# A change to a kernel

A Trainium2 kernel in raw Bass for eight cores. Each change is traced through the code before it is run; then its result is given, and at the end why.

## The inputs

From the reference program:

~~~python
kernel_name = 'mk_seq_postln_d1_jaxref_1024_0634b2'
def setup_inputs(seed: int = 0):
    np.random.seed(seed)
    _w = jnp.asarray
    def _L0_attn_setup():
        import jax, jax.numpy as jnp
        import numpy as np
        B, S, E, H, D = (2, 2048, 1024, 16, 64)
        key = jax.random.key(seed)
        ks = jax.random.split(key, 9)
        sc = 0.02
        return {'x': jax.random.normal(ks[0], (B, S, E), dtype=jnp.float32), 'Wq': jax.random.normal(ks[1], (H, E, D), dtype=jnp.float32) * sc, 'bq': jax.random.normal(ks[2], (H, D), dtype=jnp.float32) * sc, 'Wk': jax.random.normal(ks[3], (H, E, D), dtype=jnp.float32) * sc, 'bk': jax.random.normal(ks[4], (H, D), dtype=jnp.float32) * sc, 'Wv': jax.random.normal(ks[5], (H, E, D), dtype=jnp.float32) * sc, 'bv': jax.random.normal(ks[6], (H, D), dtype=jnp.float32) * sc, 'Wo': jax.random.normal(ks[7], (E, E), dtype=jnp.float32) * sc, 'bo': jax.random.normal(ks[8], (E,), dtype=jnp.float32) * sc}
    _L0_attn_in = _L0_attn_setup()
    def _L0_ffn_setup():
        import jax, jax.numpy as jnp
        import numpy as np
        DIM = 1024
        HIDDEN = 3072
        SCALE = 1.0 / 127.0
        def _dequant(w_int, dtype):
            return w_int.astype(dtype) * jnp.asarray(SCALE, dtype)
        key = jax.random.key(seed)
        k_x, k_g, k_u, k_d = jax.random.split(key, 4)
        x = jax.random.normal(k_x, (4, 2048, DIM), dtype=jnp.float32)
        w_gate = jax.random.randint(k_g, (HIDDEN, DIM), -127, 128, dtype=jnp.int32)
        w_up = jax.random.randint(k_u, (HIDDEN, DIM), -127, 128, dtype=jnp.int32)
        w_down = jax.random.randint(k_d, (DIM, HIDDEN), -127, 128, dtype=jnp.int32)
        return {'x': x, 'w_gate': w_gate, 'w_up': w_up, 'w_down': w_down}
    _L0_ffn_in = _L0_ffn_setup()
    _d = {
        "L0_attn_x": _L0_attn_in["x"],
        "L0_attn_Wq": _L0_attn_in["Wq"],
        "L0_attn_bq": _L0_attn_in["bq"],
        "L0_attn_Wk": _L0_attn_in["Wk"],
        "L0_attn_bk": _L0_attn_in["bk"],
        "L0_attn_Wv": _L0_attn_in["Wv"],
        "L0_attn_bv": _L0_attn_in["bv"],
        "L0_attn_Wo": _L0_attn_in["Wo"],
        "L0_attn_bo": _L0_attn_in["bo"],
        "L0_ffn_w_gate": _L0_ffn_in["w_gate"],
        "L0_ffn_w_up": _L0_ffn_in["w_up"],
        "L0_ffn_w_down": _L0_ffn_in["w_down"],
    }
    _x0 = _d["L0_attn_x"]
    _d["L0_attn_x"] = jax.random.normal(jax.random.fold_in(jax.random.key(seed), 1), (4, 4096, 1024), dtype=_x0.dtype)
    del _x0
    return _d
~~~

## The kernel

This version passes the check below. Parts that the changes do not touch are left out, as marked.

~~~python
import numpy as np
import ml_dtypes
from contextlib import ExitStack
import concourse.bass as bass
import concourse.mybir as mybir
from concourse.bass_utils import run_bass_kernel_spmd
F32 = mybir.dt.float32
BF16 = mybir.dt.bfloat16
I32 = mybir.dt.int32
AF = mybir.ActivationFunctionType
ALU = mybir.AluOpType
SEQ, EMB, NHEAD, DHEAD, HID = 4096, 1024, 16, 64, 3072
NPAIR, NEC, NHC = 8, 8, 24
NQ = 2048
NTC = SEQ // 128
# ... lines 16 to 23 stand in the diff
class Plan:
    def __init__(self):
        self.tiles = []
        self.blocks = []
# ... lines 28 to 38 stand in the diff
                c = 8 * t
                own = [[(kc, 0, 512)] for kc in range(c + 1)]
                own += [[(c + 1, 0, 448), (c + 7, 448, 64)], [(c + 2, 0, 384), (c + 6, 384, 128)],
                        [(c + 3, 0, 320), (c + 5, 320, 192)], [(c + 4, 0, 256)]]
                first = len(self.tiles)
                for i, pieces in enumerate(own):
                    if i >= c:
                        self.masked[len(self.tiles)] = len(self.masked)
# ... lines 47 to 171 stand in the diff
            for qt in range(8 * half, 8 * half + 8):
                self._unit('Y', qt, 0)
                if qt % 8:
                    self.dve.append(('N', 16 + qt - 1))
                self._unit('Y', qt, 1)
                self.act.append(('R', 16 + qt))
            self.dve.append(('N', 16 + qt))
    def _new(self, *unit):
        self.unit_no[unit] = len(self.units)
        self.units.append(unit)
# ... lines 182 to 188 stand in the diff
def build():
    nc = bass.Bass("TRN2", target_bir_lowering=False)
    es = ExitStack()
    d = {}
    for name, shape, dt in [
        ('x', (8, 128, NEC, 512), F32), ('xq', (NQ, EMB), F32),
# ... lines 195 to 205 stand in the diff
    es.enter_context(nc.sbuf_tensor('arena', [128, 207 * KB], mybir.dt.uint8))
    def place(name, kb, shape, dt):
        return nc.alloc_sbuf_tensor_at(name, list(shape), dt, offset=SBUF0 + int(kb * KB))
    o_allT = place('o_allT', 0, [128, NPAIR, NQ], BF16)
    x1T = place('x1T', 0, [128, NEC, NQ], BF16)
    xT = place('xT', 32, [128, NEC, SEQ], BF16)
    x1 = place('x1', 32, [128, 16, EMB], BF16)
# ... lines 213 to 241 stand in the diff
    st = place('st', 206.78125, [128, 2, 2, 6], F32)
    mv = place('mv', 206.875, [128, 2, 2], F32)
    ln_sb = place('ln_sb', 206.90625, [128, 2, 1], F32)
# ... lines 245 to 254 stand in the diff
    ntile = len(plan.tiles)
    def sem(name):
# ... lines 257 to 263 stand in the diff
    sem_wv = [sem(f'sem_wv{i}') for i in range(2)]
    sem_wo = sem('sem_wo')
    sem_wgu = [sem(f'sem_wgu{i}') for i in range(4)]
    sem_wd = sem('sem_wd')
    sem_xq = [sem(f'sem_xq{i}') for i in range(2)]
    sem_unit = sem('sem_unit')
    sem_ev = sem('sem_ev')
# ... lines 271 to 279 stand in the diff
    sem_mv = sem('sem_mv')
    sem_ln = sem('sem_ln')
    sem_rs = sem('sem_rs')
    sem_n = sem('sem_n')
    sem_g = sem('sem_g')
    sem_u = sem('sem_u')
# ... lines 286 to 299 stand in the diff
                    sp.wait_ge(sem_unit, plan.done('V', 3, 15))
                else:
                    sp.wait_ge(sem_ev, plan.done('W', qt - 2, 1))
                sp.dma_start(xq_sb[:, qt % 2], d['xq'][qt * 128:(qt + 1) * 128]).then_inc(
                    sem_xq[qt % 2], 16)
            for j in range(16):
                sp.wait_ge(sem_n, 16 + j + 1)
                sp.dma_start(y[j * 128:(j + 1) * 128], y2[:, j % NY2]).then_inc(sem_y[j % NY2], 16)
            for i in range(NY2):
                sp.wait_ge(sem_y[i], 16 * (16 // NY2))
        @block.gpsimd
        def _(pool):
            def load_qk(p):
                if p >= 2:
                    pool.wait_ge(sem_unit, plan.done('K', p - 2, 7))
                    pool.wait_ge(sem_unit, plan.done('Q', p - 2, 3))
                pool.dma_start(wk_sb[:, p % 2], d['wk'][p]).then_inc(sem_wk[p % 2], 16)
                pool.dma_start(wq_sb[:, p % 2], d['wq'][p]).then_inc(sem_wq[p % 2], 16)
            def load_v(g):
                if g >= 2:
                    pool.wait_ge(sem_unit, plan.done('V', g - 2, 15))
                pool.dma_start(wv_sb[:, g % 2], d['wv'][g]).then_inc(sem_wv[g % 2], 16)
            def load_x(b):
                pool.dma_start(xT[:, :, b * 512:(b + 1) * 512], d['x'][b]).then_inc(sem_xin[b], 16)
            def add_bias(qt):
                pool.wait_ge(sem_xq[qt % 2], 16 * (qt // 2 + 1))
                pool.tensor_add(xq_sb[:, qt % 2], xq_sb[:, qt % 2], bo_sb[:]).then_inc(sem_xqb, 1)
            def load_gu(i):
                if i >= 4:
                    pool.wait_ge(sem_u, 2 * (i - 3))
# ... lines 330 to 340 stand in the diff
            for b in range(2, 8):
# ... lines 342 to 351 stand in the diff
            add_bias(1)
            pool.wait_ge(sem_unit, plan.done('K', 7, 7))
# ... lines 354 to 415 stand in the diff
                _, qt, half = unit
                if qt % 8 == 0 and half == 0:
                    pe.wait_ge(sem_h, 48 * (qt // 8 + 1))
                    pe.wait_ge(sem_wd, 16 * 6)
                for hc in range(NHC):
                    inst = pe.matmul(ps[:], hT[:, hslot(hc), (qt % 8) * 128:(qt % 8 + 1) * 128],
# ... lines 422 to 424 left out
            def scores(g):
                p, t, pieces, _, place = plan.tiles[g]
                if place == 0:
                    pe.wait_ge(sem_ev, plan.done('K', p, 2 * t + 1))
                    pe.wait_ge(sem_ev, plan.done('Q', p, t))
                if g >= 2:
                    pe.wait_ge(sem_exp, g - 1)
                for kc, c0, n in pieces:
                    for h in range(2):
                        r = slice(64 * h, 64 * h + 64)
                        inst = pe.matmul(ps_s[g % 2][:, h, c0:c0 + n],
                                         K2T[r, p % 2, kc * 128:(kc + 1) * 128],
# ... lines 437 to 480 stand in the diff
                q1 = (w // 48) * 1024 + half * 512
                if w < 2:
                    pe.wait_ge(sem_exp, ntile - 1 + w)
                if half == 0:
                    pe.wait_ge(sem_wgu[i % 4], 32 * (i // 4 + 1))
                if hc == 0:
                    pe.wait_ge(sem_ev, plan.done('T', q1 // 128 + 3))
                if w >= 2:
                    pe.wait_ge(sem_silu, w - 1)
                for ec in range(NEC):
                    inst = pe.matmul(bank[:, 0, :], wgb[:, i % 4, ec, :], x1T[:, ec, q1:q1 + 512],
                                     start=(ec == 0), stop=(ec == NEC - 1))
                inst.then_inc(sem_g, 1)
                if w >= 2:
                    pe.wait_ge(sem_h, w - 1)
                for ec in range(NEC):
# ... lines 497 to 537 stand in the diff
                    act.wait_ge(sem_mv, no + 1)
                    act.activation(ln_sb[:, no % 2], mv[:, no % 2, 1:2], AF.Ln,
                                   bias=eps_sb[:]).then_inc(sem_ln, 1)
                    act.wait_ge(sem_ln, no + 1)
# ... lines 542 to 550 left out
        def _(dve):
            def project(unit, ps):
                kind, a, i = unit
                if kind == 'K':
                    dve.tensor_scalar(K2T[:, a % 2, i * 512:(i + 1) * 512], ps[:],
                                      bk_sb[:, a:a + 1], None, ALU.add).then_inc(sem_ev, 1)
                elif kind == 'Q':
# ... lines 558 to 576 stand in the diff
                    dve.wait_ge(sem_bn, 2 * norm + 2)
                    dve.bn_aggr(mv[:, norm % 2, :], st[:, norm % 2]).then_inc(sem_mv, 1)
            def rows_out(unit, ps, no):
                _, qt, half = unit
                cols = slice(half * 512, (half + 1) * 512)
                if half == 0:
                    dve.wait_ge(sem_xqb, qt + 1)
                    if qt >= 2:
                        dve.wait_ge(sem_n, qt - 1)
                dve.tensor_add(y1[:, qt % 2, cols], ps[:], xq_sb[:, qt % 2, cols]).then_inc(sem_ev, 1)
                dve.wait_ge(sem_ev, no + 1)
                statistics(y1[:, qt % 2, cols], half, qt)
            def down(unit, ps, no):
                _, qt, half = unit
                cols = slice(half * 512, (half + 1) * 512)
                if half == 0 and qt >= NY2:
                    dve.wait_ge(sem_y[qt % NY2], 16 * (qt // NY2))
                dve.scalar_tensor_tensor(y2[:, qt % NY2, cols], ps[:], FS2, x1[:, qt, cols],
# ... lines 595 to 608 stand in the diff
                        dve.tensor_copy(x1T[:, :, qt * 128:(qt + 1) * 128],
                                        ps[:].bitcast(BF16).rearrange("p (e k) -> p e k", k=128)
                                        ).then_inc(sem_ev, 1)
                    elif unit[0] == 'Y':
# ... lines 613 to 615 left out
                elif what == 'M':
                    dve.wait_ge(sem_exp, no + 1)
                    for kc, c0, n in plan.tiles[no][2]:
                        part = PT[:, no % NSLOT, :, c0:c0 + 64]
                        inst = dve.tensor_mul(part, part,
# ... lines 621 to 633 stand in the diff
                        src, dst = y1[:, no % 2], x1[:, no]
                    else:
                        src = dst = y2[:, (no - 16) % NY2]
                    dve.tensor_scalar(dst, src, mv[:, no % 2, 0:1], rs[:, no % 2],
                                      ALU.subtract, ALU.mult).then_inc(sem_n, 1)
                else:
# ... lines 640 to 642 left out
                    if no == 48:
                        dve.wait_ge(sem_unit, plan.done('Y', 7, 1))
# ... lines 645 to 648 left out
def _prep_shared(inp):
    bf = ml_dtypes.bfloat16
# ... lines 651 to 654 left out
    bq = np.asarray(inp['L0_attn_bq'], np.float32)
    bk = np.asarray(inp['L0_attn_bk'], np.float32)
    bv = np.asarray(inp['L0_attn_bv'], np.float32)
    bo = np.asarray(inp['L0_attn_bo'], np.float32)
# ... lines 659 to 668 left out
    sh = {}
# ... lines 670 to 672 left out
    v1 = vfm.reshape(NEC, 128, EMB).transpose(1, 0, 2)
    sh['wv'] = np.ascontiguousarray(
        v1.reshape(128, NEC, 4, 256).transpose(2, 0, 1, 3))
    sh['wo'] = np.ascontiguousarray(Wo.reshape(NPAIR, 128, EMB).transpose(1, 0, 2))
# ... lines 677 to 693 stand in the diff
    return np.concatenate([np.arange(128 * c + 64 * r, 128 * c + 64 * r + 64) for c in range(NTC)])
def _key_order(r):
    own = np.arange(64 * r, 64 * r + 64)
    return np.concatenate([own, (own + 64) % 128])
def _mask(r):
    keys, rows = _key_order(r), np.arange(64 * r, 64 * r + 64)
    return np.ascontiguousarray((keys[:, None] <= rows[None, :]).astype(ml_dtypes.bfloat16))
def kernel(**inputs):
    inp = {k: np.asarray(v) for k, v in inputs.items()}
    x = np.asarray(inp['L0_attn_x'], np.float32)
    sh = _prep_shared(inp)
# ... lines 705 to 720 left out
~~~

## The check

Each version is built for the chip and then run in the instruction-level simulator with its race detector on. The run must end, and the outputs must be finite and agree with the reference within bounds. A version can fail by a data race, a semaphore race, a deadlock, NaN or inf, wrong values, a read of memory that it has not written, or a refusal by the build. The simulator fills memory that was never written with NaN and refuses most reads of bytes that still belong to an earlier tile. The race detector takes semaphore waits and drains, with what follows from them, as order. Queue order serves between TensorE's matmuls and transposes, except in the row-tile case below; on another engine it does not order a compute instruction's write after an earlier compute instruction's read, whatever the distance. It also counts as data races, when nothing orders them, two engines on one PSUM bank and 32-partition quadrant, reads included; two matmuls from different row tiles of one tiling mode into one bank and quadrant; and two Pool instructions in which different Q7 cores both read or both write the same 16 partitions, the cores being counted from each operand's start partition. A wait on an engine's compute instruction covers its earlier compute instructions. Most reads of SBUF or PSUM bytes last written under another tensor's name are refused, padding included.

## Change 1, to the kernel above

~~~diff
--- before.py
+++ after.py
@@ -16,8 +16,9 @@
 SCALE = 0.125
 FS2 = 1.0 / (127.0 * 127.0)
 EPS = 1e-5
-NSLOT = 8
+NSLOT = 7
 LAG = 3
+GAP = 1.5
 NY2 = 4
 SBUF0 = 16512
 KB = 1024
@@ -28,11 +29,10 @@
         self.block_tiles = []
         self.units = []
         self.unit_no = {}
+        self.row_units = []
         self.pe = []
         self.act = []
         self.dve = []
-        self.batches = []
-        self.batch_of = {}
         self.masked = {}
         for p in range(NPAIR):
             for t in range(4):
@@ -47,125 +47,112 @@
                     self.tiles.append((p, t, pieces, sum(x[2] for x in pieces), i))
                 self.blocks.append((p, t))
                 self.block_tiles.append(range(first, len(self.tiles)))
+        self._first_units()
         self._attention()
         self._network()
-    def _attention(self):
-        due = {}
-        for b, own in enumerate(self.block_tiles):
-            for i in range(0, len(own), 2):
-                group = list(own[i:i + 2])
-                n = len(self.batches)
-                self.batches.append((b, group))
-                self.batch_of.update(dict.fromkeys(group, n))
-                due.setdefault(min(group[-1] + LAG, len(self.tiles) - 1), []).append(n)
+    def _first_units(self):
         for i in range(8):
             self._unit('K', 0, i)
-            for g in range(2):
-                self._unit('V', g, 2 * i)
-                self._unit('V', g, 2 * i + 1)
+            self._unit('V', 0, 2 * i)
+            self._unit('V', 0, 2 * i + 1)
             if i % 2:
                 self._unit('Q', 0, i // 2)
-        steps, sums, held = [], [], None
-        norms = {}
-        for g, (p, t, _, _, place) in enumerate(self.tiles):
-            if t == 0 and place == 0:
-                steps = self._beside_pair(p)
-                in_pair = 0
-            self.pe.append(('S', g))
-            self.act.append(('X', g))
-            for qt in norms.get(g - 2, ()):
-                self.act.append(('R', qt))
-            for m in (g - 1, g) if g == len(self.tiles) - 1 else (g - 1,):
-                if m in self.masked:
-                    self.dve.append(('M', m))
-            for qt in norms.get(g - 3, ()):
-                self.dve.append(('N', qt))
-            for n in due.get(g, ()):
-                self.pe.append(('PV', n))
-                b, group = self.batches[n]
-                if group[-1] == self.block_tiles[b][-1]:
-                    self.dve.append(('D', b))
-                    sums.append((b, g))
-            in_pair += 1
-            if in_pair % 2 or in_pair == 68:
-                while True:
-                    waiting = sums and sums[0][1] < g
-                    between = not steps or steps[0][1][-1] == 0
-                    if waiting and between:
-                        self._unit('B', sums.pop(0)[0])
-                    elif not steps or (steps[0][0] > in_pair and not waiting):
-                        break
-                    if not steps or (between and steps[0][0] > in_pair):
-                        break
-                    _, (*unit, step) = steps.pop(0)
-                    if step == 0:
-                        held = self._new(*unit)
-                    self.pe.append(('U', held, step, step))
-                    if step == 7:
-                        self.dve.append(('E', held))
-                        if unit[0] == 'W' and unit[2] == 1:
-                            norms.setdefault(g, []).append(unit[1])
-        assert not steps
-        for g, some in norms.items():
-            last = len(self.tiles) - 1
-            if g + 2 > last:
-                self.act.extend(('R', qt) for qt in some)
-            if g + 3 > last:
-                self.dve.extend(('N', qt) for qt in some)
-        for b, _ in sums:
-            self._unit('B', b)
-    def _beside_pair(self, p):
-        def spread(units, first, last):
-            steps = [u + (i,) for u in units for i in range(8)]
-            return [(first + (last - first) * n // len(steps), s) for n, s in enumerate(steps)]
-        nxt = [('K', p + 1, i) for i in range(8)] + [('Q', p + 1, i) for i in range(4)]
-        g = p // 2 + 1
-        if p < 2:
-            return spread(nxt, 1, 66)
-        if p < 6 and p % 2 == 0:
-            return spread(nxt + [('V', g, i) for i in range(8)], 1, 66)
-        if p < 6:
-            return spread([('V', g, i) for i in range(8, 16)] + nxt, 1, 66)
-        if p == 6:
-            return spread(nxt[:4] + nxt[8:10], 1, 66)
-        def rows(qts, behind):
-            out = []
-            for qt in qts:
-                out += [('W', qt, 0), ('W', qt, 1)]
-                if qt >= behind:
-                    out.append(('T', qt - behind))
-            return out
-        pair = [('K', 7, i) for i in range(4, 8)] + [('Q', 7, i) for i in range(2, 4)]
-        return (spread(pair, 1, 14) + spread(rows(range(0, 4), 1), 14, 28) +
-                spread(rows(range(4, 8), 1), 28, 49) + spread(rows(range(8, 12), 1), 49, 67))
+            if 1 <= i <= 4:
+                self._unit('V', 1, i - 1)
+    def _attention(self):
+        slots = self._slots()
+        n = len(self.tiles)
+        steps = []
+        for k, (first, last) in enumerate(slots):
+            steps += [(first + (last - first) * e / 8, k, e) for e in range(8)]
+        norms, parts = {}, []
+        for g in range(n + LAG):
+            b4 = g - LAG
+            if b4 >= 0 and b4 < n - LAG:
+                self.pe.append(('PV', (b4, b4 % 2)))
+            if g < n:
+                self.pe.append(('S', g))
+                self.act.append(('X', g))
+                for qt in norms.pop(g - 2, ()):
+                    self.act.append(('R', qt))
+                    norms.setdefault(-g - 1, []).append(qt)
+                self._steps(steps, g + 0.5, norms, g)
+                if g - 1 in self.masked:
+                    self.dve.append(('M', g - 1))
+                if parts:
+                    self.dve.append(('B', parts.pop(0)))
+                for qt in norms.pop(-g, ()):
+                    self.dve.append(('N', qt))
+                if b4 >= 0:
+                    if b4 < n - LAG:
+                        self.pe.append(('PV', (b4, 1 - b4 % 2)))
+                    self._block_end(b4, parts)
+                self._steps(steps, g + 1, norms, g)
+        self.dve.append(('M', n - 1))
+        self._steps(steps, 2 * n, norms, n - 1)
+        for some in norms.values():
+            self.act.extend(('R', qt) for qt in some if ('R', qt) not in self.act)
+            self.dve.extend(('N', qt) for qt in some)
+        for qt in range(4):
+            self._unit('T', qt)
+        for g in range(n - LAG, n):
+            self.pe.append(('PV', (g, g % 2)))
+            self._unit('T', 4 + g - (n - LAG))
+            self.pe.append(('PV', (g, 1 - g % 2)))
+            self._block_end(g, parts)
+        self._unit('T', 7)
+    def _block_end(self, g, parts):
+        p, t, _, _, _ = self.tiles[g]
+        b = 4 * p + t
+        if g == self.block_tiles[b][-1]:
+            self.dve.append(('D', b))
+            parts.extend((b, i) for i in range(4))
+            if b == len(self.blocks) - 1:
+                self.dve.extend(('B', x) for x in parts)
+    def _steps(self, steps, now, norms, g):
+        while steps and steps[0][0] < now:
+            _, k, e = steps.pop(0)
+            self.pe.append(('R', (k, e)))
+            if e == 7 and k:
+                no = self.row_units[k - 1]
+                self.dve.append(('E', no))
+                if self.units[no][0] == 'W' and self.units[no][2] == 1:
+                    norms.setdefault(g, []).append(self.units[no][1])
+    def _slots(self):
+        def kq(p):
+            return [('K', p, 0), ('K', p, 1), ('Q', p, 0), ('K', p, 2), ('K', p, 3), ('Q', p, 1),
+                    ('K', p, 4), ('K', p, 5), ('Q', p, 2), ('K', p, 6), ('K', p, 7), ('Q', p, 3)]
+        def v(g, first, last):
+            return [('V', g, i) for i in range(first, last)]
+        beside = [(0, 68, kq(1) + v(1, 4, 10)), (68, 136, v(1, 10, 16) + kq(2)),
+                  (136, 204, kq(3) + v(2, 0, 6)), (204, 272, v(2, 6, 12) + kq(4)),
+                  (272, 340, v(2, 12, 16) + kq(5) + v(3, 0, 2)), (340, 408, v(3, 2, 8) + kq(6)),
+                  (408, 440, v(3, 8, 16)), (440, 476, kq(7)[:9]), (476, 490, kq(7)[9:]),
+                  (492, 540, [('W', qt, half) for qt in range(8) for half in range(2)])]
+        slots = []
+        for first, last, units in beside:
+            each = (last - first) / len(units)
+            for i, unit in enumerate(units):
+                self.row_units.append(self._new(*unit))
+                slots.append((first + each * i, first + each * (i + 1) - GAP))
+        slots.append((last, last + 1))
+        return slots
     def _network(self):
         def waves(*ws):
             for w in ws:
                 self.pe.append(('G', w))
                 self.act.append(('G', w))
                 self.dve.append(('H', w))
-        def project(*qts):
-            for qt in qts:
-                self._unit('W', qt, 0)
-                self._unit('W', qt, 1)
-        def stats(*norms):
-            self.act.extend(('R', n) for n in norms)
-            self.dve.extend(('N', n) for n in norms)
-        def transpose(*qts):
-            for qt in qts:
-                self._unit('T', qt)
         waves(0, 1, 2)
-        project(12)
-        transpose(11)
-        project(13)
-        stats(12, 13)
-        waves(3, 4)
-        transpose(12, 13)
-        project(14, 15)
-        stats(14, 15)
-        waves(5, 6)
-        transpose(14, 15)
-        waves(*range(7, 48))
+        for qt in range(8, 16):
+            self._unit('W', qt, 0)
+            self._unit('W', qt, 1)
+            self.act.append(('R', qt))
+            waves(2 * qt - 13)
+            self.dve.append(('N', qt))
+            waves(2 * qt - 12)
+            self._unit('T', qt)
+        waves(*range(19, 48))
         for half in range(2):
             if half:
                 waves(*range(48, 96))
@@ -182,7 +169,7 @@
         return self.unit_no[unit]
     def _unit(self, *unit):
         u = self._new(*unit)
-        self.pe.append(('U', u, 0, 7))
+        self.pe.append(('U', u))
         self.dve.append(('E', u))
     def done(self, *unit):
         return self.unit_no[unit] + 1
@@ -195,11 +182,10 @@
         ('wq', (NPAIR, 128, NEC, 128), F32), ('wk', (NPAIR, 128, NEC, 128), F32),
         ('wv', (4, 128, NEC, 256), F32), ('wo', (128, NPAIR, EMB), F32),
         ('bq', (128, NPAIR), F32), ('bk', (128, NPAIR), F32),
-        ('bo', (128, EMB), F32), ('bv', (128, EMB), F32),
+        ('bo', (128, EMB), F32), ('bv', (128, 4, 256), F32),
         ('wg', (NHC, 128, NEC, 128), I32), ('wu', (NHC, 128, NEC, 128), I32),
         ('wd', (128, NHC, EMB), I32),
         ('mk', (128, 64), BF16), ('ident', (128, 128), BF16),
-        ('ones_col', (128, 32), BF16), ('pick', (128, 128), BF16),
     ]:
         d[name] = nc.dram_tensor(name, list(shape), dt, kind="ExternalInput").ap()
     y = nc.dram_tensor('y', [NQ, EMB], F32, kind="ExternalOutput").ap()
@@ -213,29 +199,25 @@
     y2 = place('y2', 64, [128, NY2, EMB], F32)
     wgb = place('wgb', 80, [128, 4, NEC, 128], BF16)
     wub = place('wub', 88, [128, 4, NEC, 128], BF16)
-    V2 = place('V2', 96, [128, 2, NTC, 256], BF16)
+    V2 = place('V2', 96, [128, 2, NTC, 2, 3, 64], BF16)
     wo_sb = place('wo_sb', 96, [128, NPAIR, EMB], BF16)
     hT = place('hT', 96, [128, NHC, 1024], BF16)
-    K2T = place('K2T', 128, [128, 2, SEQ], BF16)
-    Q2T = place('Q2T', 144, [128, 2, NQ], BF16)
+    K2T = place('K2T', 144, [128, 2, SEQ], BF16)
+    y1 = place('y1', 144, [128, 2, EMB], F32)
     wd_sb = place('wd_sb', 144, [128, NHC, EMB], BF16)
-    wq_sb = place('wq_sb', 152, [128, 2, NEC, 128], BF16)
-    wk_sb = place('wk_sb', 156, [128, 2, NEC, 128], BF16)
-    wv_sb = place('wv_sb', 160, [128, 2, NEC, 256], BF16)
-    xq_sb = place('xq_sb', 160, [128, 2, EMB], F32)
-    PT = place('PT', 168, [128, NSLOT, 2, 512], BF16)
-    y1 = place('y1', 184, [128, 2, EMB], F32)
-    bv_sb = place('bv_sb', 192, [128, EMB], F32)
+    Q2T = place('Q2T', 160, [128, 2, NQ], BF16)
+    bo_sb = place('bo_sb', 160, [128, EMB], F32)
+    wq_sb = place('wq_sb', 168, [128, 2, NEC, 128], BF16)
+    wk_sb = place('wk_sb', 172, [128, 2, NEC, 128], BF16)
+    wv_sb = place('wv_sb', 176, [128, 2, NEC, 256], BF16)
+    xq_sb = place('xq_sb', 176, [128, 2, EMB], F32)
+    PT = place('PT', 184, [128, NSLOT, 2, 512], BF16)
     gs = place('gs', 192, [128, 2, 512], BF16)
-    bo_sb = place('bo_sb', 196, [128, EMB], F32)
-    o_sb = place('o_sb', 200, [128, 512], F32)
+    o_sb = place('o_sb', 198, [128, 2, 512], F32)
     rb_sb = place('rb_sb', 202, [128, 512], F32)
-    den_sb = place('den_sb', 204, [128, 512], BF16)
-    zeros = place('zeros', 205, [128, 512], BF16)
-    pick_sb = place('pick_sb', 206, [128, 128], BF16)
-    ident = place('ident_sb', 206.25, [128, 128], BF16)
-    mask_sb = place('mask_sb', 206.5, [128, 64], BF16)
-    onescol = place('onescol', 206.625, [128, 32], BF16)
+    bv_sb = place('bv_sb', 204, [128, 2, 256], F32)
+    ident = place('ident_sb', 206, [128, 128], BF16)
+    mask_sb = place('mask_sb', 206.25, [128, 64], BF16)
     bq_sb = place('bq_sb', 206.6875, [128, NPAIR], F32)
     bk_sb = place('bk_sb', 206.71875, [128, NPAIR], F32)
     eps_sb = place('eps_sb', 206.75, [128, 1], F32)
@@ -245,10 +227,9 @@
     rs = place('rs', 206.9375, [128, 2, 1], F32)
     ps_s = [es.enter_context(nc.psum_tensor(f'ps_s{i}', [128, 2, 512], F32)) for i in range(2)]
     ps_u = [es.enter_context(nc.psum_tensor(f'ps_u{i}', [128, 512], F32)) for i in range(2)]
-    ps_o = es.enter_context(nc.psum_tensor('ps_o', [128, 512], F32))
-    ps_den = es.enter_context(nc.psum_tensor('ps_den', [128, 512], F32))
-    def own(ec, qt):
-        return xT[:, ec, qt * 1024:(qt + 1) * 1024].rearrange("p (c k) -> p c k", k=128)[:, :, 0:64]
+    ps_o = es.enter_context(nc.psum_tensor('ps_o', [128, 2, 512], F32))
+    def own(ec, qt, part):
+        return xT[part, ec, qt * 1024:(qt + 1) * 1024].rearrange("p (c k) -> p c k", k=128)[:, :, 0:64]
     def hslot(hc):
         return (hc + 8) % NHC
     plan = Plan()
@@ -257,7 +238,8 @@
         return es.enter_context(nc.semaphore(name))
     sem_const = sem('sem_const')
     sem_bo = sem('sem_bo')
-    sem_zero = sem('sem_zero')
+    sem_bv = [sem(f'sem_bv{i}') for i in range(2)]
+    sem_set = sem('sem_set')
     sem_xin = [sem(f'sem_xin{i}') for i in range(8)]
     sem_wk = [sem(f'sem_wk{i}') for i in range(2)]
     sem_wq = [sem(f'sem_wq{i}') for i in range(2)]
@@ -271,9 +253,12 @@
     sem_s = sem('sem_s')
     sem_exp = sem('sem_exp')
     sem_mask = sem('sem_mask')
+    sem_half = sem('sem_half')
     sem_pv = sem('sem_pv')
-    sem_den = sem('sem_den')
+    sem_low = sem('sem_low')
     sem_o = sem('sem_o')
+    sem_sum = sem('sem_sum')
+    sem_rb = sem('sem_rb')
     sem_on = sem('sem_on')
     sem_xqb = sem('sem_xqb')
     sem_bn = sem('sem_bn')
@@ -286,14 +271,18 @@
     sem_silu = sem('sem_silu')
     sem_h = sem('sem_h')
     sem_y = [sem(f'sem_y{i}') for i in range(NY2)]
-    consts = [('bq', bq_sb), ('bk', bk_sb), ('bv', bv_sb), ('mk', mask_sb), ('pick', pick_sb),
-              ('ones_col', onescol), ('ident', ident)]
+    consts = [('bq', bq_sb), ('bk', bk_sb), ('mk', mask_sb),
+              ('ident', ident)]
     with nc.Block() as block:
         @block.sync
         def _(sp):
             for name, dst in consts:
                 sp.dma_start(dst[:], d[name]).then_inc(sem_const, 16)
-            sp.wait_ge(sem_xin[7], 16)
+            sp.dma_start(bv_sb[:], d['bv'][:, 0:2]).then_inc(sem_const, 16)
+            for g in range(2, 4):
+                sp.wait_ge(sem_ev, plan.done('V', g - 2, 15))
+                sp.dma_start(bv_sb[:, g % 2], d['bv'][:, g]).then_inc(sem_bv[g % 2], 16)
+            sp.wait_ge(sem_s, plan.block_tiles[4 * 6 + 3][-1] + 1)
             sp.dma_start(bo_sb[:], d['bo']).then_inc(sem_bo, 16)
             for qt in range(16):
                 if qt < 2:
@@ -330,11 +319,11 @@
                 hc = i % NHC
                 pool.dma_start(wgb[:, i % 4], d['wg'][hc]).then_inc(sem_wgu[i % 4], 16)
                 pool.dma_start(wub[:, i % 4], d['wu'][hc]).then_inc(sem_wgu[i % 4], 16)
-            pool.memset(zeros[:], 0.0).then_inc(sem_zero, 1)
-            pool.memset(eps_sb[:], EPS).then_inc(sem_zero, 1)
             pool.dma_start(wk_sb[:, 0], d['wk'][0]).then_inc(sem_wk[0], 16)
             load_x(0)
             load_v(0)
+            pool.memset(V2[:, :, :, :, 1, :], 1.0).then_inc(sem_set, 1)
+            pool.memset(eps_sb[:], EPS).then_inc(sem_set, 1)
             load_x(1)
             load_v(1)
             pool.dma_start(wq_sb[:, 0], d['wq'][0]).then_inc(sem_wq[0], 16)
@@ -342,10 +331,12 @@
                 load_x(b)
             load_qk(1)
             load_v(2)
+            load_qk(2)
+            load_qk(3)
             load_v(3)
-            for p in range(2, NPAIR):
+            for p in range(4, NPAIR):
                 load_qk(p)
-            pool.wait_ge(sem_pv, plan.batch_of[plan.block_tiles[4 * 5 + 3][-1]] + 1)
+            pool.wait_ge(sem_pv, plan.block_tiles[4 * 5 + 3][-1] + 1)
             pool.dma_start(wo_sb[:], d['wo']).then_inc(sem_wo, 16)
             pool.wait_ge(sem_bo, 16)
             add_bias(0)
@@ -354,62 +345,87 @@
             pool.wait_ge(sem_unit, plan.done('Q', 7, 3))
             for i in range(4):
                 load_gu(i)
-            for qt in range(2, 16):
+            for qt in range(2, 10):
                 add_bias(qt)
-            for i in range(4, 8):
-                load_gu(i)
-            pool.wait_ge(sem_pv, len(plan.batches))
+            for qt in range(10, 16):
+                load_gu(qt - 6)
+                add_bias(qt)
+            pool.wait_ge(sem_pv, ntile)
             pool.wait_ge(sem_n, 16)
             for c in range(6):
                 pool.dma_start(wd_sb[:, 4 * c:4 * c + 4],
                                d['wd'][:, 4 * c:4 * c + 4]).then_inc(sem_wd, 16)
-                load_gu(8 + c)
-            for i in range(14, 2 * NHC):
+                load_gu(10 + c)
+            for i in range(16, 2 * NHC):
                 load_gu(i)
         @block.tensor
         def _(pe):
-            def project(unit, ps, span):
+            def project(unit, ps, e, rows, **where):
                 kind, a, i = unit
-                if kind == 'K' and span[0] == 0:
+                first = rows.start == 0
+                if kind == 'K':
+                    inst = pe.matmul(ps[:], wk_sb[rows, a % 2, e, :], xT[rows, e, i * 512:(i + 1) * 512],
+                              start=(first and e == 0), stop=(e == 7), skip_group_check=True, **where)
+                elif kind == 'Q':
+                    inst = pe.matmul(ps[:].rearrange("p (c k) -> p c k", k=64), wq_sb[rows, a % 2, e, :],
+                              own(e, i, rows), start=(first and e == 0), stop=(e == 7),
+                              skip_group_check=True, **where)
+                elif kind == 'V':
+                    c, h = 2 * i + e // 4, e // 4
+                    for ec in (2 * (e % 4), 2 * (e % 4) + 1):
+                        inst = pe.matmul(ps[:, h * 256:(h + 1) * 256], xT[rows, ec, c * 128:(c + 1) * 128],
+                                  wv_sb[rows, a % 2, ec, :], start=(first and h == 0 and ec == 0),
+                                  stop=(ec == 7), skip_group_check=True, **where)
+                else:
+                    qt, half = a, i
+                    inst = pe.matmul(ps[:], o_allT[rows, e, qt * 128:(qt + 1) * 128],
+                              wo_sb[rows, e, half * 512:(half + 1) * 512],
+                              start=(first and e == 0), stop=(e == 7), skip_group_check=True, **where)
+                return inst
+            def inputs(unit):
+                kind, a, i = unit
+                if kind == 'K':
                     pe.wait_ge(sem_wk[a % 2], 16 * (a // 2 + 1))
                     if a == 0:
                         pe.wait_ge(sem_xin[i], 16)
-                if kind == 'Q' and span[0] == 0 and i == 0:
+                elif kind == 'Q':
                     pe.wait_ge(sem_wq[a % 2], 16 * (a // 2 + 1))
-                if kind == 'V' and span[0] == 0 and i == 0:
+                elif kind == 'V':
                     pe.wait_ge(sem_wv[a % 2], 16 * (a // 2 + 1))
-                for ec in range(span[0], span[1] + 1):
-                    if kind == 'K':
-                        inst = pe.matmul(ps[:], wk_sb[:, a % 2, ec, :],
-                                         xT[:, ec, i * 512:(i + 1) * 512],
-                                         start=(ec == 0), stop=(ec == 7))
-                    elif kind == 'Q':
-                        inst = pe.matmul(ps[:].rearrange("p (c k) -> p c k", k=64),
-                                         wq_sb[:, a % 2, ec, :], own(ec, i),
-                                         start=(ec == 0), stop=(ec == 7))
-                    else:
-                        c, h = 2 * i + ec // 4, ec // 4
-                        for e in (2 * (ec % 4), 2 * (ec % 4) + 1):
-                            inst = pe.matmul(ps[:, h * 256:(h + 1) * 256],
-                                             xT[:, e, c * 128:(c + 1) * 128],
-                                             wv_sb[:, a % 2, e, :],
-                                             start=(e == 0), stop=(e == 7))
+                else:
+                    pe.wait_ge(sem_wo, 16)
+                    pe.wait_ge(sem_on, 2 * (4 * 7 + a // 4 + 1))
+            def bank_free(no):
+                if no >= 2:
+                    pe.wait_ge(sem_ev, no - 1)
+            def whole(no):
+                bank_free(no)
+                inputs(plan.units[no])
+                for e in range(8):
+                    inst = project(plan.units[no], ps_u[no % 2], e, slice(0, 128))
                 return inst
-            def rows_out(unit, ps, span):
-                _, qt, half = unit
-                if span[0] == 0:
-                    pe.wait_ge(sem_wo, 16)
-                    pe.wait_ge(sem_on, 4 * 7 + qt // 4 + 1)
-                for hdc in range(span[0], span[1] + 1):
-                    inst = pe.matmul(ps[:], o_allT[:, hdc, qt * 128:(qt + 1) * 128],
-                                     wo_sb[:, hdc, half * 512:(half + 1) * 512],
-                                     start=(hdc == 0), stop=(hdc == 7))
-                return inst
-            def transposed(qt, ps, span):
-                if span[0] == 0:
-                    pe.wait_ge(sem_n, qt + 1)
+            def slot_step(k, e):
+                lower = plan.row_units[k] if k < len(plan.row_units) else None
+                upper = plan.row_units[k - 1] if k else None
+                if lower is not None:
+                    if e == 0:
+                        bank_free(lower)
+                        inputs(plan.units[lower])
+                    inst = project(plan.units[lower], ps_u[lower % 2], e, slice(0, 64),
+                                   tile_position=(0, 0))
+                    if e == 7:
+                        inst.then_inc(sem_low, 1)
+                if upper is not None:
+                    if e == 0:
+                        pe.wait_ge(sem_low, k)
+                    inst = project(plan.units[upper], ps_u[upper % 2], e, slice(64, 128),
+                                   tile_position=(64, 0))
+                    if e == 7:
+                        inst.then_inc(sem_unit, 1)
+            def transposed(qt, ps):
+                pe.wait_ge(sem_n, qt + 1)
                 out = ps[:].bitcast(BF16).rearrange("p (e k) -> p e k", k=128)
-                for ec in range(span[0], span[1] + 1):
+                for ec in range(NEC):
                     inst = pe.transpose(out[:, ec, :], x1[:, qt, ec * 128:(ec + 1) * 128], ident[:])
                 return inst
             def down(unit, ps):
@@ -437,44 +453,30 @@
                                          Q2T[r, p % 2, (t + 1) * 512 - n:(t + 1) * 512],
                                          start=True, stop=True, tile_position=(64 * h, 0))
                 inst.then_inc(sem_s, 1)
-            def products(n):
-                b, group = plan.batches[n]
-                p, t = plan.blocks[b]
-                last = plan.block_tiles[b][-1]
-                if plan.tiles[group[0]][4] == 0:
-                    pe.wait_ge(sem_ev, plan.done('V', p // 2, 15))
-                    if b:
-                        pe.wait_ge(sem_o, b)
-                        pe.wait_ge(sem_den, b)
-                for g in group:
+            def products(g, second):
+                p, t, pieces, _, place = plan.tiles[g]
+                b = 4 * p + t
+                first_pass = second == g % 2
+                if first_pass:
+                    if place == 0:
+                        pe.wait_ge(sem_ev, plan.done('V', p // 2, 4 * t + 3))
+                        if b:
+                            pe.wait_ge(sem_o, b)
                     if g in plan.masked:
                         pe.wait_ge(sem_mask, plan.masked[g] + 1)
                     else:
                         pe.wait_ge(sem_exp, g + 1)
-                    for kc, c0, n in plan.tiles[g][2]:
-                        for h in range(2):
-                            v0 = (p % 2) * 128 + 64 * h
-                            pe.matmul(ps_o[64 * h:64 * h + 64, 512 - n:512],
-                                      V2[:, (p // 2) % 2, kc, v0:v0 + 64],
-                                      PT[:, g % NSLOT, h, c0:c0 + n],
-                                      start=(kc == 0), stop=(g == last),
-                                      tile_position=(0, 64 * h), skip_group_check=True)
-                for g in group:
-                    place = plan.tiles[g][4]
-                    for kc, c0, n in plan.tiles[g][2]:
-                        for h in range(2):
-                            r = 64 * h + 32 * (place % 2)
-                            inst = pe.matmul(ps_den[r:r + 32, 512 - n:512], onescol[:],
-                                             PT[:, g % NSLOT, h, c0:c0 + n],
-                                             start=(place < 2 and n == 512), stop=(g == last),
-                                             tile_position=(0, r), skip_group_check=True)
-                    if t == 0 and place == 0:
-                        for h in range(2):
-                            r = 64 * h + 32
-                            inst = pe.matmul(ps_den[r:r + 32, :], onescol[:], zeros[:],
-                                             start=True, stop=False,
-                                             tile_position=(0, r), skip_group_check=True)
-                inst.then_inc(sem_pv, 1)
+                else:
+                    pe.wait_ge(sem_half, g + 1)
+                for kc, c0, n in pieces:
+                    for r0, h in ((0, second), (64, 1 - second)):
+                        rows = slice(r0, r0 + 64)
+                        v = V2[rows, (p // 2) % 2, kc, p % 2, h:h + 2, :]
+                        inst = pe.matmul(ps_o[:, h, 512 - n:512], v.rearrange("k s d -> k (s d)"), PT[rows, g % NSLOT, h, c0:c0 + n],
+                                         start=(first_pass and place == 0),
+                                         stop=(g == plan.block_tiles[b][-1] and not first_pass),
+                                         tile_position=(r0, 0), skip_group_check=True)
+                inst.then_inc(sem_half if first_pass else sem_pv, 1)
             def wave(w):
                 i, half = w // 2, w % 2
                 bank, hc = ps_s[w % 2], i % NHC
@@ -497,41 +499,37 @@
                     inst = pe.matmul(bank[:, 1, :], wub[:, i % 4, ec, :], x1T[:, ec, q1:q1 + 512],
                                      start=(ec == 0), stop=(ec == NEC - 1))
                 inst.then_inc(sem_u, 1)
-            pe.wait_ge(sem_const, 16 * len(consts))
-            pe.wait_ge(sem_zero, 2)
-            for what, no, *span in plan.pe:
+            pe.wait_ge(sem_const, 16 * (len(consts) + 1))
+            pe.wait_ge(sem_set, 2)
+            for what, no in plan.pe:
                 if what == 'U':
                     unit, ps = plan.units[no], ps_u[no % 2]
-                    if span[0] == 0 and no >= 2:
-                        pe.wait_ge(sem_ev, no - 1)
-                    if unit[0] == 'B':
-                        pe.wait_ge(sem_den, unit[1] + 1)
-                        inst = pe.matmul(ps[:], pick_sb[:], den_sb[:], start=True, stop=True)
-                    elif unit[0] == 'W':
-                        inst = rows_out(unit, ps, span)
-                    elif unit[0] == 'T':
-                        inst = transposed(unit[1], ps, span)
+                    if unit[0] == 'T':
+                        bank_free(no)
+                        inst = transposed(unit[1], ps)
                     elif unit[0] == 'Y':
+                        bank_free(no)
                         inst = down(unit, ps)
                     else:
-                        inst = project(unit, ps, span)
-                    if span[1] == 7:
-                        inst.then_inc(sem_unit, 1)
+                        inst = whole(no)
+                    inst.then_inc(sem_unit, 1)
+                elif what == 'R':
+                    slot_step(*no)
                 elif what == 'S':
                     scores(no)
                 elif what == 'PV':
-                    products(no)
+                    products(*no)
                 else:
                     wave(no)
         @block.scalar
         def _(act):
-            act.wait_ge(sem_zero, 2)
+            act.wait_ge(sem_set, 2)
             for what, no in plan.act:
                 if what == 'X':
                     cols = plan.tiles[no][3]
                     act.wait_ge(sem_s, no + 1)
                     if no >= NSLOT:
-                        act.wait_ge(sem_pv, plan.batch_of[no - NSLOT] + 1)
+                        act.wait_ge(sem_pv, no - NSLOT + 1)
                     act.activation(PT[:, no % NSLOT, :, 0:cols], ps_s[no % 2][:, :, 0:cols], AF.Exp,
                                    scale=SCALE).then_inc(sem_exp, 1)
                 elif what == 'R':
@@ -558,19 +556,34 @@
                     dve.tensor_scalar(Q2T[:, a % 2, i * 512:(i + 1) * 512], ps[:],
                                       bq_sb[:, a:a + 1], None, ALU.add).then_inc(sem_ev, 1)
                 else:
-                    bias = bv_sb[:, a * 256:(a + 1) * 256].unsqueeze(1)
-                    dve.tensor_add(V2[:, a % 2, 2 * i:2 * i + 2, :],
-                                   ps[:].rearrange("p (c f) -> p c f", c=2),
-                                   bias.broadcast_to([128, 2, 256])).then_inc(sem_ev, 1)
-            def normalised(b, ps, no):
+                    bias = bv_sb[:, a % 2].rearrange("p (s d) -> p s d", d=64)
+                    if i == 0 and a >= 2:
+                        dve.wait_ge(sem_bv[a % 2], 16)
+                    src = ps[:].rearrange("p (c s d) -> p c s d", c=2, d=64)
+                    for pair in range(2):
+                        f = slice(2 * pair, 2 * pair + 2)
+                        inst = dve.tensor_add(
+                            V2[:, a % 2, 2 * i:2 * i + 2, pair, 0:3:2, :], src[:, :, f, :],
+                            bias[:, f, :].unsqueeze(1).broadcast_to([128, 2, 2, 64]))
+                    inst.then_inc(sem_ev, 1)
+            def normalised(b, part):
                 p, t = plan.blocks[b]
-                if b:
-                    dve.wait_ge(sem_on, b)
-                dve.reciprocal(rb_sb[:], ps[:]).then_inc(sem_ev, 1)
-                dve.wait_ge(sem_ev, no + 1)
-                dve.wait_ge(sem_o, b + 1)
-                dve.tensor_mul(o_allT[:, p, t * 512:(t + 1) * 512], o_sb[:],
-                               rb_sb[:]).then_inc(sem_on, 1)
+                low, high = slice(0, 64), slice(64, 128)
+                if part == 0:
+                    dve.wait_ge(sem_o, b + 1)
+                    if b:
+                        dve.wait_ge(sem_on, 2 * b)
+                    dve.tensor_copy(rb_sb[low, :], o_sb[high, 0, :]).then_inc(sem_sum, 1)
+                    dve.tensor_copy(rb_sb[high, :], o_sb[low, 1, :]).then_inc(sem_sum, 1)
+                elif part < 3:
+                    cols = slice((part - 1) * 256, part * 256)
+                    dve.wait_ge(sem_sum, 2 * (b + 1))
+                    dve.reciprocal(rb_sb[:, cols], rb_sb[:, cols]).then_inc(sem_rb, 1)
+                else:
+                    dve.wait_ge(sem_rb, 2 * (b + 1))
+                    for h, rows in enumerate((low, high)):
+                        dve.tensor_mul(o_allT[rows, p, t * 512:(t + 1) * 512], o_sb[rows, h, :],
+                                       rb_sb[rows, :]).then_inc(sem_on, 1)
             def statistics(row, half, norm):
                 dve.bn_stats(st[:, norm % 2, half, :], row).then_inc(sem_bn, 1)
                 if half == 1:
@@ -595,14 +608,12 @@
                                          ALU.mult, ALU.add).then_inc(sem_ev, 1)
                 dve.wait_ge(sem_ev, no + 1)
                 statistics(y2[:, qt % NY2, cols], half, 16 + qt)
-            dve.wait_ge(sem_const, 16 * len(consts))
+            dve.wait_ge(sem_const, 16 * (len(consts) + 1))
             for what, no in plan.dve:
                 if what == 'E':
                     unit, ps = plan.units[no], ps_u[no % 2]
                     dve.wait_ge(sem_unit, no + 1)
-                    if unit[0] == 'B':
-                        normalised(unit[1], ps, no)
-                    elif unit[0] == 'W':
+                    if unit[0] == 'W':
                         rows_out(unit, ps, no)
                     elif unit[0] == 'T':
                         qt = unit[1]
@@ -621,13 +632,12 @@
                                               mask_sb[:].unsqueeze(1).broadcast_to([128, 2, 64]))
                     inst.then_inc(sem_mask, 1)
                 elif what == 'D':
-                    done = plan.batch_of[plan.block_tiles[no][-1]] + 1
-                    dve.wait_ge(sem_pv, done)
+                    dve.wait_ge(sem_pv, plan.block_tiles[no][-1] + 1)
                     if no:
-                        dve.wait_ge(sem_unit, plan.done('B', no - 1))
-                        dve.wait_ge(sem_on, no)
-                    dve.tensor_copy(den_sb[:], ps_den[:]).then_inc(sem_den, 1)
+                        dve.wait_ge(sem_on, 2 * no)
                     dve.tensor_copy(o_sb[:], ps_o[:]).then_inc(sem_o, 1)
+                elif what == 'B':
+                    normalised(*no)
                 elif what == 'N':
                     dve.wait_ge(sem_rs, no + 1)
                     if no < 16:
@@ -677,17 +687,12 @@
     sh['bq'] = np.ascontiguousarray(bq.reshape(NPAIR, 128).T)
     sh['bk'] = np.ascontiguousarray(bk.reshape(NPAIR, 128).T)
     sh['bo'] = np.ascontiguousarray(np.broadcast_to(bo.reshape(1, EMB), (128, EMB)))
-    sh['bv'] = np.ascontiguousarray(np.broadcast_to(bv.reshape(1, EMB), (128, EMB)))
+    sh['bv'] = np.ascontiguousarray(np.broadcast_to(bv.reshape(1, 4, 256), (128, 4, 256)))
     sh['wg'] = np.ascontiguousarray(
         wg.reshape(NHC, 128, NEC, 128).transpose(0, 3, 2, 1))
     sh['wu'] = np.ascontiguousarray(
         wu.reshape(NHC, 128, NEC, 128).transpose(0, 3, 2, 1))
     sh['wd'] = np.ascontiguousarray(wd.T.reshape(NHC, 128, EMB).transpose(1, 0, 2))
-    sh['ones_col'] = np.ones((128, 32), bf)
-    pick = np.zeros((128, 128), bf)
-    pick[0:64:32, 0:64] = 1
-    pick[64:128:32, 64:128] = 1
-    sh['pick'] = pick
     sh['ident'] = np.eye(128, dtype=bf)
     return sh
 def own_rows(r):
~~~

### Trace

1. The hunks in order.
   - `NSLOT` goes 8→7, and `GAP` is new.
   - The plan gets `_first_units`, `_slots`, `_steps` and `_block_end`.
   - The batches become two passes per tile.
   - Waves 3 to 18 are interleaved with W 8–15.
   - `ones_col`, `pick` and `zeros` go, and bv becomes (128,4,256).
   - SBUF is laid out anew, V2 gains a ones slot, and `ps_o` takes two banks while `ps_den` goes.
   - `sem_bv/set/half/low/sum/rb` are new.
   - SP reloads bv, and Pool loads and adds biases in another order.
   - PE gets `slot_step`, `whole` and the new `products`.
   - DVE writes V into a strided target, and `normalised` runs in four parts.

2. Space, in KiB. V2 is 2·32·2·3·64·2 B = 48, so 96–144. K2T 144–160, Q2T 160–168, wq to 172, wk to 176, wv to 184, PT 14 to 198, o_sb 4 to 202, rb_sb to 204, bv_sb to 206, ident to 206.25, mask to 206.375; the next begins at 206.6875. The arena is 207. PSUM is 4+2+2 = 8 banks. Both fit.

3. Numbering. A block has 8t+5 tiles: 5, 13, 21, 29, so 68 per pair and n = 544. `_first_units` makes 8+16+4+4 = 32 units. `_slots` numbers all row units consecutively from 32 before any T exists. PE completes them in that order through uppers, and DVE E entries follow it, so `sem_unit` and `sem_ev` match `done`. B no longer increments either.

4. Can two row tiles meet in one `ps_u` bank? Slot k runs lower unit k and upper unit k-1, consecutive numbers and so opposite banks. The upper half of one unit follows its lower half through `pe.wait_ge(sem_low, k)`, and lower k-1 raised it to k. Unit no reuses the bank of no-2 only after `sem_ev` ≥ no-1. The last slot (540,541) has no lower. Closed.

5. Can they meet in `ps_o`? The first pass of g has second = g%2, with bank h=second fed by rows 0–63. The other pass swaps and waits `sem_half` ≥ g+1. Tile g+1 begins with (g+1)%2 = 1-g%2, the same assignment as the pass before. So row tiles change only across a wait, also in the tail 541–543 and across blocks. Place 0 is always one full 512-column piece, so each bank gets its `start` once and every column is written. A new block waits `sem_o` ≥ b.

6. Arithmetic. For h=0 the stationary operand is [V0, ones]: output on partitions 0–63, sums on 64–127. For h=1 it is [ones, V1], reversed. `rb_sb[low]` takes `o_sb[high, 0]` and `rb_sb[high]` takes `o_sb[low, 1]`, then each product pairs its own rows. Both inputs of each `tensor_mul` start in one quadrant. The copy has one input, so shifting partitions raises no two-input hazard.

7. V units start only at h=0, ec=0. Do columns 256–511 accumulate stale data? The Trainium skill's PSUM page says `first_mm` clears the whole bank's bits over the written quadrants, and a flagless matmul overwrites where clear. All 128 output partitions are covered, so the second half overwrites and the upper pass adds. Correct.

8. Ones. Pool memsets slot 1 of V2 and increments `sem_set`; PE waits for 2 before anything. DVE writes only slots 0 and 2, after a `sem_unit` from PE. The memset view is partition plus [2,32,2,64], four free dimensions whose outer three join with step 192; the ISA's tensor layout has four dimensions, so it fits.

9. bv. Groups 0 and 1 come in the fifth constant DMA, and both engines wait for 16·5. Group 2 overwrites slot 0 after V(0,15) on `sem_ev`; group 3 overwrites slot 1 after V(1,15). DVE waits `sem_bv[a%2]` at i=0. `inst.then_inc` sits on the second add, which covers the first.

10. Readiness and overwrites.
    - kq(2) runs at 90–136 with its last upper at 136–138; pair 2's t=3 begins at 175.
    - V(2,0) is near 181, after PV(135) at g=138.
    - V(2,15) is early in 272–340, needed from 311.
    - V(3,11) ends near 426, and the PV of tile 426 is at g=429.
    - V(3,15) ends at 442, needed at 450.
    - Q(7,3) ends at 493, needed at 515.
    - W(0) at 492 needs block 28, normalised by g=487; W(4) at 516 needs block 29, finished near 500.

    No wait points forward in the plan.

11. DVE order. D(b) queues four parts and one pops per following g. The shortest block has 5 tiles, so all four precede the next D, which waits `sem_on` ≥ 2b. `rb_sb` is guarded by `sem_on`, `sem_sum` and `sem_rb`. Block 31's parts are appended directly after its D. W(7,1) ends at g=540, its R is at 542 and N at 543, before T(7).

12. Overlaps.
    - y1 lies on K2T[:,0] (pair 6, scores finished; the `sem_unit` of W covers them).
    - bo_sb 160–164 lies on Q2T[:,0], behind `sem_s` for block 27.
    - xq_sb lies on wv_sb, after V(3,15).
    - wo_sb 96–112 lies on V2[:,0] (96–120), after pair 5's products; pairs 6 and 7 use 120–144.
    - x1 and wgb lie on xT, after Q(7,3).
    - wd 144–192 waits `sem_pv` 544 and `sem_n` 16.

13. gs 192–194 is PT slot 4, and tile 543 uses slot 543%7 = 4. Can ACT overwrite it early? Wave 0's matmul raises `sem_g` after PV(543) in PE order, and a wait on it covers earlier ones. The G branch on ACT is left out, but silu reads that wave's result.

14. Pool deadlock? load_gu(4) needs waves 0–1, and add_bias(10) follows, while W(10) comes after wave 6. load_gu(9) needs waves 0–11, and W(15) comes after wave 16. Wave 18 needs i=9, loaded just before add_bias(15). Wave 8 (i=4) follows W(10). load_v(3) needs V(1,15) near g=90, before load_qk(4) is needed at 226. Each is satisfied.

15. PT with 7 slots: X(g) waits PV(g-7), issued at g-4, and S(g) waits X(g-2). hT for hc 16, on wo_sb, starts at wave 32, after W(15). x1T(qt) lies on o_allT columns whose W is finished.

16. Forecast. The riskiest access is the two row tiles accumulating into one `ps_o` bank, closed by `pe.wait_ge(sem_half, g + 1)` with the alternating pass order. No fault was found; what remains is the four-dimension memset and the left-out lines. The version should pass.

Verdict before the run: it passes the check (chance of passing: 83 in 100).

### Result

The version passed the check. It also gave the right result on a Trainium2 chip.

## Why change 1 passed

A near version failed with a data race:

~~~text
PsumBankConflict: PSUM bank conflict (core 0): PE WRITE(ps_o) and the earlier PE WRITE(ps_o) both use PSUM bank 7, partitions 0-31, and nothing orders them: the earlier instruction is PE instruction #436 and engine PE is only synchronized with PE instructions through #426. PSUM collision: two Tensor Engine matmuls from different row tiles (stationary operands at SBUF partitions 64 and 0, tiling mode 64x128) write the same PSUM bank quadrant (partitions 0-127 and 0-127) without ordering. The PE array runs different row tiles of one tiling mode concurrently; on trn2 this is NRT error 1004 (PSUM_COLLISION) at 4 or more fp32 columns per matmul and silently wrong sums at 1-2 columns.
[cut]
~~~

From that version to this one (the hunks that bear on the fault; 5 others are left out):

~~~diff
--- before.py
+++ after.py
@@ -254,5 +254,7 @@
     sem_exp = sem('sem_exp')
     sem_mask = sem('sem_mask')
+    sem_half = sem('sem_half')
     sem_pv = sem('sem_pv')
+    sem_low = sem('sem_low')
     sem_o = sem('sem_o')
     sem_sum = sem('sem_sum')
@@ -409,7 +412,11 @@
                         bank_free(lower)
                         inputs(plan.units[lower])
-                    project(plan.units[lower], ps_u[lower % 2], e, slice(0, 64),
-                            tile_position=(0, 0))
+                    inst = project(plan.units[lower], ps_u[lower % 2], e, slice(0, 64),
+                                   tile_position=(0, 0))
+                    if e == 7:
+                        inst.then_inc(sem_low, 1)
                 if upper is not None:
+                    if e == 0:
+                        pe.wait_ge(sem_low, k)
                     inst = project(plan.units[upper], ps_u[upper % 2], e, slice(64, 128),
                                    tile_position=(64, 0))
@@ -460,4 +467,6 @@
                     else:
                         pe.wait_ge(sem_exp, g + 1)
+                else:
+                    pe.wait_ge(sem_half, g + 1)
                 for kc, c0, n in pieces:
                     for r0, h in ((0, second), (64, 1 - second)):
@@ -468,6 +477,5 @@
                                          stop=(g == plan.block_tiles[b][-1] and not first_pass),
                                          tile_position=(r0, 0), skip_group_check=True)
-                if not first_pass:
-                    inst.then_inc(sem_pv, 1)
+                inst.then_inc(sem_half if first_pass else sem_pv, 1)
             def wave(w):
                 i, half = w // 2, w % 2
~~~

The riskiest place is `products`. Each tile runs two passes into the two banks of `ps_o`. In the first pass of tile 0 (`second` = 0), rows 0–63 feed h=0 and rows 64–127 feed h=1; the second pass swaps them, so each bank gets a matmul from the other row tile. Queue order does not serve across row tiles: the check states this, and the Trainium skill's PSUM page reports error 1004 or wrong sums on trn2.

`pe.wait_ge(sem_half, g + 1)`, raised by the last matmul of the first pass, orders the swap. The next tile starts with `(g + 1) % 2`, the assignment just used, so no further wait is needed there.

The near version lacked that wait and incremented only after the second pass. Its message names two PE writes of `ps_o`, bank 7, with stationary operands at partitions 64 and 0, and PE synchronized only through #426 while the earlier write is #436. That is the swap; which tile it was is likely tile 0, since the message gives no tile.

The near version also lacked `sem_low`. In most slots `bank_free(lower)` already orders the two halves of a unit in `ps_u`: it waits for the evacuation of unit k-2, whose last upper matmul was issued after the last lower matmul of unit k-1. In slot 1 it waits only for a unit of `_first_units`, and the last slot has no lower unit and so no `bank_free`, so there the halves were open to the same fault; that failure was not run. Here `pe.wait_ge(sem_low, k)` closes it in every slot.

The trace in hindsight. The forecast was right. Step 5 decided it, by following the row-tile assignment through both passes and into the next tile. Step 4 did the same for `ps_u`. Step 13 rested partly on the left-out activation branch for `gs`; the pass shows no race there in the simulator. The build's acceptance settles the doubt of step 8 about the memset over `V2[:, :, :, :, 1, :]`. The separate chip run gave the right result.

To carry over. When a contraction is split into row tiles of one tiling mode that add into one PSUM bank and quadrant, list which row tile writes each bank in successive passes, and require a semaphore wait or an explicit drain wherever the row tile changes, including between the lower and upper halves of one unit.
